# A change to a kernel

A Trainium2 kernel in raw Bass. Each change is traced through the code before it is run; then its result is given, and at the end why.

## The inputs

From the reference program:

~~~python
kernel_name = 'mk_seq_preln_d1_jaxref_r4_ef20d3'
_drawn_inputs = setup_inputs
def setup_inputs(seed: int=0):
    np.random.seed(seed)
    _w = jnp.asarray
    def _L0_attn_setup():
        import jax, jax.numpy as jnp
        import numpy as np
        B, L, DM, ED, N, R, K = (2, 256, 256, 512, 16, 64, 4)
        key = jax.random.key(seed)
        ks = jax.random.split(key, 8)
        s = 0.02
        x = jax.random.normal(ks[0], (B, L, DM), jnp.float32)
        in_proj_w = jax.random.normal(ks[1], (2 * ED, DM), jnp.float32) * s
        conv_w = jax.random.normal(ks[2], (ED, 1, K), jnp.float32) * 0.3
        x_proj_w = jax.random.normal(ks[3], (R + 2 * N, ED), jnp.float32) * s
        dt_proj_w = jax.random.normal(ks[4], (ED, R), jnp.float32) * R ** (-0.5)
        dt_proj_b = jax.random.uniform(ks[5], (ED,), jnp.float32, minval=-4.6, maxval=-2.3)
        A_log = jnp.log(jnp.tile(jnp.arange(1, N + 1, dtype=jnp.float32), (ED, 1)))
        D = jnp.ones((ED,), jnp.float32)
        out_proj_w = jax.random.normal(ks[6], (DM, ED), jnp.float32) * s
        return dict(x=x, in_proj_w=in_proj_w, conv_w=conv_w, x_proj_w=x_proj_w, dt_proj_w=dt_proj_w, dt_proj_b=dt_proj_b, A_log=A_log, D=D, out_proj_w=out_proj_w)
    _L0_attn_in = _L0_attn_setup()
    def _L0_ffn_setup():
        import jax, jax.numpy as jnp
        import numpy as np
        D_MODEL = 256
        EXPERT_DIM = 128
        N_EXPERTS = 8
        TOP_K = 2
        def _sq_relu(h):
            return jnp.square(jax.nn.relu(h))
        key = jax.random.key(seed)
        ks = jax.random.split(key, 6)
        s = 0.02
        x = jax.random.normal(ks[0], (2, 512, D_MODEL), dtype=jnp.float32)
        Ws1 = jax.random.normal(ks[1], (D_MODEL, EXPERT_DIM), dtype=jnp.float32) * s
        Ws2 = jax.random.normal(ks[2], (EXPERT_DIM, D_MODEL), dtype=jnp.float32) * s
        W1 = jax.random.normal(ks[3], (N_EXPERTS, D_MODEL, EXPERT_DIM), dtype=jnp.float32) * s
        W2 = jax.random.normal(ks[4], (N_EXPERTS, EXPERT_DIM, D_MODEL), dtype=jnp.float32) * s
        Wr = jax.random.normal(ks[5], (D_MODEL, N_EXPERTS), dtype=jnp.float32) * s
        return {'x': x, 'Ws1': Ws1, 'Ws2': Ws2, 'W1': W1, 'W2': W2, 'Wr': Wr}
    _L0_ffn_in = _L0_ffn_setup()
    _d = {'L0_attn_x': _L0_attn_in['x'], 'L0_attn_in_proj_w': _L0_attn_in['in_proj_w'], 'L0_attn_conv_w': _L0_attn_in['conv_w'], 'L0_attn_x_proj_w': _L0_attn_in['x_proj_w'], 'L0_attn_dt_proj_w': _L0_attn_in['dt_proj_w'], 'L0_attn_dt_proj_b': _L0_attn_in['dt_proj_b'], 'L0_attn_A_log': _L0_attn_in['A_log'], 'L0_attn_D': _L0_attn_in['D'], 'L0_attn_out_proj_w': _L0_attn_in['out_proj_w'], 'L0_ffn_Ws1': _L0_ffn_in['Ws1'], 'L0_ffn_Ws2': _L0_ffn_in['Ws2'], 'L0_ffn_W1': _L0_ffn_in['W1'], 'L0_ffn_W2': _L0_ffn_in['W2'], 'L0_ffn_Wr': _L0_ffn_in['Wr']}
    _x0 = _d['L0_attn_x']
    _d['L0_attn_x'] = jax.random.normal(jax.random.fold_in(jax.random.key(seed), 1), (8, 1024, 256), dtype=_x0.dtype)
    del _x0
    return _d
def setup_inputs(seed=0):
    import zlib
    import numpy as np
    out = dict(_drawn_inputs(seed))
    spreads = {'L0_attn_D': (1.0, 0.2)}
    factors = {}
    for name, (base, spread) in spreads.items():
        noise = np.random.default_rng([zlib.crc32(name.encode()), seed]).standard_normal(out[name].shape)
        drawn = base * np.exp(spread * noise) if base else spread * noise
        out[name] = jnp.asarray(drawn.astype(out[name].dtype))
    for name, factor in factors.items():
        out[name] = (out[name] * factor).astype(out[name].dtype)
    return out
~~~

## The kernel

This version passes the check below. Parts that the changes do not touch are left out, as marked.

~~~python
from contextlib import ExitStack
import concourse.bass as bass
from concourse import mybir
F32 = mybir.dt.float32
I32 = mybir.dt.int32
ALU = mybir.AluOpType
ACT = mybir.ActivationFunctionType
P = 128
# ... lines 9 to 21 stand in the diff
        for s in range(steps):
            for stage, off, i in places.get(s, ()):
                if 0 <= c + off < n_chunks and (stage, c + off, i) not in at:
                    at[stage, c + off, i] = len(at)
    return at
def mamba_moe(nc, x, in_wT, conv_w, x_wT, dt_wT, dt_b, A_log, D, out_wT, Ws1, Ws2, W1, W2, Wr, out):
    NB, L, DM = x.shape
    ED = out_wT.shape[0]
    N = A_log.shape[1]
    K = conv_w.shape[2]
    R = dt_wT.shape[0]
    F = Ws1.shape[1]
    NE = Wr.shape[1]
    G = ED // P
    KD = DM // P
    TB = CH // P
    HV = L // CH
    NQ = NB * HV
    FX = R + 2 * N
    Q = 2
    KT = P // Q
    J = CH // P
    NP = N // Q
    S = G * NP
    DR, HR, XR, BR, UR = 4, 4, 6, 12, 2
    assert HV == 2 and KD == 2 and FX == 96 and N == 16 and F == P and G == 4 and S == 32
    x_v = x.rearrange("b (h t p) d -> (b h) p t d", h=HV, p=P)
# ... lines 49 to 55 stand in the diff
    with ExitStack() as ctx:
        def sb(name, shape, dt=F32):
            return ctx.enter_context(nc.sbuf_tensor(name, shape, dt))
        def pb(name, cols=512):
            return ctx.enter_context(nc.psum_tensor(name, [P, cols], F32))
        def sem(name):
            return ctx.enter_context(nc.semaphore(name))
# ... lines 63 to 70 left out
        w_s1 = sb("w_s1", [P, KD, F])
        w_s2 = sb("w_s2", [P, DM])
        w_r = sb("w_r", [P, KD, NE])
        ident = sb("ident", [P, P])
# ... lines 75 to 88 left out
        xp = sb("xp", [P, G, K - 1 + CH])
        xc = sb("xc", [P, XR, CH])
        gate = [sb(f"gate{i}", [P, TB, ED]) for i in range(2)]
        dbc = sb("dbc", [FX + 1, CH])
# ... lines 93 to 98 left out
        hs = sb("hs", [P, HR, Q, CH])
        hlast = sb("hlast", [P, G, N])
        ygT = sb("ygT", [P, G, CH])
# ... lines 102 to 108 left out
        x2n = sb("x2n", [P, TB, DM])
        x2T = sb("x2T", [P, KD, CH])
        hT = x2n[:, :, :].rearrange("p t d -> p (t d)")[:, 0:CH]
# ... lines 112 to 118 stand in the diff
        BX = [pb("BX0", Q * CH), pb("BX1", Q * CH)]
        Y = [pb("Y0"), pb("Y1")]
        PA, PB = pb("PA"), pb("PB")
        def bank_of(stage, c, i):
            if (stage, c, i) in a_use:
                return PA, a_use[stage, c, i], s_pa, s_pa_out
            return PB, b_use[stage, c, i], s_pb, s_pb_out
        s_win, s_wt, s_x, s_xr = sem("s_win"), sem("s_wt"), sem("s_x"), sem("s_xr")
# ... lines 127 to 134 stand in the diff
        s_halo, s_xp, s_tap, s_xc, s_gate, s_abs, s_ex, s_ln, s_u, s_xcd, s_bd = (
            sem("s_halo"), sem("s_xp"), sem("s_tap"), sem("s_xc"), sem("s_gate"), sem("s_abs"), sem("s_ex"), sem("s_ln"), sem("s_u"),
            sem("s_xcd"), sem("s_bd"))
        s_res, s_st2, s_mv2, s_ve2, s_rs2, s_neg2, s_sh2, s_xn2 = (
            sem("s_res"), sem("s_st2"), sem("s_mv2"), sem("s_ve2"), sem("s_rs2"), sem("s_neg2"), sem("s_sh2"),
            sem("s_xn2"))
        s_max, s_ist, s_gap, s_ge, s_den, s_prob, s_relu, s_h = (
# ... lines 142 to 147 left out
        def pe_bx(e, k):
# ... lines 149 to 154 left out
            if g == 0:
                e.wait_ge(s_bd, NP * c + p + 1)
            slot = (NP * c + p) % BR
            for j in range(J):
                for q in range(Q):
                    rows = slice(q * KT, (q + 1) * KT)
# ... lines 161 to 183 stand in the diff
            e.wait_ge(s_pa_out, a_use["trc", c, kk])
            for t in range(TB):
                mm = e.transpose(PA[:, t * P:(t + 1) * P], xt[:, t, kk * P:(kk + 1) * P], ident[:, :])
            mm.then_inc(s_pa, 1)
        def pe_xp(e, c, g):
            e.wait_ge(s_pa_out, max(a_use["xp", c, g], a_use["trc", c, 1] + 1))
            for kk in range(KD):
                mm = e.matmul(PA[:, :], w_in[:, kk, g * P:(g + 1) * P], xnT[:, kk, :], start=(kk == 0),
                              stop=(kk == KD - 1))
            mm.then_inc(s_pa, 1)
        def pe_z(e, c, t):
            bank, n, done, out = bank_of("z", c, t)
            e.wait_ge(out, n)
            for kk in range(KD):
                mm = e.matmul(bank[:, :], xnT[:, kk, t * P:(t + 1) * P], w_in[:, kk, ED:2 * ED], start=(kk == 0),
                              stop=(kk == KD - 1))
            mm.then_inc(done, 1)
        def pe_dbc(e, c, part):
            if part == 0:
                e.wait_ge(s_pa_out, a_use["dbc", c, 0])
            for g in (2 * part, 2 * part + 1):
                e.wait_ge(s_xc, G * c + g + 1)
                mm = e.matmul(PA[0:FX, :], w_x[:, g, :], xc[:, (G * c + g) % XR, :], start=(g == 0), stop=(g == G - 1))
            if part:
                mm.then_inc(s_pa, 1)
        def pe_bt(e, c):
            e.wait_ge(s_pa_out, max(a_use["bt", c, 0], a_use["dbc", c, 0] + 1))
            for j in range(J):
                mm = e.transpose(PA[:, j * FX:(j + 1) * FX], dbc[0:FX, j * P:(j + 1) * P], ident[0:FX, 0:FX])
            mm.then_inc(s_pa, 1)
        def pe_dt(e, c, g):
            e.wait_ge(s_pb_out, b_use["dt", c, g])
            e.wait_ge(s_pa_out, a_use["dbc", c, 0] + 1)
            e.matmul(PB[:, :], w_dt[:, g * P:(g + 1) * P],
                     dbc[:, :].rearrange("f (j q t) -> f q j t", j=J, q=Q), start=True, stop=True).then_inc(s_pb, 1)
        def pe_ut(e, c, g):
            bank, n, done, out = bank_of("ut", c, g)
            e.wait_ge(out, n)
            e.wait_ge(s_u, G * c + g + 1)
            for j in range(J):
# ... lines 224 to 238 stand in the diff
            if t2:
                mm.then_inc(s_pb, 1)
        def pe_otr(e, c, kk):
            e.wait_ge(s_pb_out, b_use["otr", c, kk])
            e.wait_ge(s_xn2, c + 1)
            for t in range(TB):
                mm = e.transpose(PB[:, t * P:(t + 1) * P], x2n[:, t, kk * P:(kk + 1) * P], ident[:, :])
            mm.then_inc(s_pb, 1)
        def pe_logits(e, c):
            e.wait_ge(s_pb_out, max(b_use["lg", c, 0], b_use["otr", c, 1] + 1))
            for t in range(TB):
                for kk in range(KD):
                    mm = e.matmul(PB[:, t * NE:(t + 1) * NE], x2T[:, kk, t * P:(t + 1) * P], w_r[:, kk, :],
# ... lines 252 to 328 stand in the diff
                        pe_bx(e, k + 2)
            e.wait_ge(s_any, 1)
            e.matmul(PA[0:1, 0:1], any_p[:, :], ones[:, :], start=True, stop=True).then_inc(s_any, 1)
        def act_exp(e, k):
            c, i = divmod(k, S)
# ... lines 334 to 341 left out
        def act_norm(e, c):
            e.wait_ge(s_sh, c + 1)
            for t in range(TB):
                ins = e.activation(xt[:, t, :], xt[:, t, :], ACT.Identity, bias=shift[:, t:t + 1], scale=rstd[:, t:t + 1])
            ins.then_inc(s_xn, 1)
# ... lines 347 to 354 stand in the diff
                e.wait_ge(s_xp, G * c)
                e.wait_ge(s_pa_out, a_use["xp", c - 1, G - 1] + 1)
            if c % HV == 0:
                e.activation(xp[:, :, 0:K - 1], halo0[:, :, :], ACT.Copy).then_inc(s_halo, 1)
            else:
                e.activation(xp[:, :, 0:K - 1], xp[:, :, CH:CH + K - 1], ACT.Copy).then_inc(s_halo, 1)
        def act_xp(e, c, g):
            e.wait_ge(s_halo, c + 1)
            e.wait_ge(s_pa, a_use["xp", c, g] + 1)
            e.activation(xp[:, g, K - 1:], PA[:, :], ACT.Copy).then_inc(s_xp, 1)
            e.wait_ge(s_xp, G * c + g + 1)
            e.activation(PA[:, :], PA[:, :], ACT.Copy, scale=w_conv[:, g, K - 1:K]).then_inc(s_tap, 1)
        def act_z(e, c, t):
            bank, n, done, out = bank_of("z", c, t)
            e.wait_ge(done, n + 1)
            if t == 0 and c >= 2:
                e.wait_ge(s_pb, b_use["yt", c - 2, G - 1] + 1)
            e.activation(gate[c % 2][:, t, :], bank[:, :], ACT.Copy).then_inc(out, 1)
        def act_silu(e, c):
            e.wait_ge(s_pa_out, a_use["xp", c, G - 1] + 1)
# ... lines 375 to 382 stand in the diff
            e.wait_ge(s_pa, a_use["dbc", c, 0] + 1)
            if on(c - 1):
                e.wait_ge(s_pa, a_use["bt", c - 1, 0] + 1)
                e.wait_ge(s_pb, b_use["dt", c - 1, G - 1] + 1)
                e.wait_ge(s_cst, 16 * Q * c)
            e.activation(dbc[0:FX, :].rearrange("f (j q t) -> f q j t", j=J, q=Q),
                         PA[0:FX, :].rearrange("f (q j t) -> f q j t", j=J, q=Q), ACT.Copy).then_inc(s_pa_out, 1)
        def act_softplus(e, c, g):
# ... lines 391 to 393 left out
            if m >= UR:
                _, n, done, _ = bank_of("ut", *divmod(m - UR, G))
# ... lines 396 to 401 left out
        def act_skip(e, c, g):
            m = G * c + g
            e.wait_ge(s_u, m + 1)
            e.wait_ge(s_pa, a_use["dbc", c, 0] + 1)
            v = xc[:, m % XR, :]
            e.activation(v, v, ACT.Copy, scale=d_skip[:, g:g + 1]).then_inc(s_xcd, 1)
        def act_ut(e, c, g):
            bank, n, done, out = bank_of("ut", c, g)
            e.wait_ge(done, n + 1)
# ... lines 411 to 424 stand in the diff
                                   scale=rstd2[:, t:t + 1])
            ins.then_inc(s_xn2, 1)
# ... lines 427 to 516 stand in the diff
            h = c % HV
            e.wait_ge(s_bx, k + 1)
            e.wait_ge(s_y, max(0, k - HR + 1))
            if h:
                e.wait_ge(s_hl, S * (c // HV) + i + 1)
# ... lines 522 to 536 left out
        def dve_tap(e, c, g, kk):
# ... lines 538 to 542 left out
                e.wait_ge(s_tap, (K - 1) * m + kk + 1)
            if kk < K - 2:
# ... lines 545 to 551 stand in the diff
            e.wait_ge(s_res, 2 * c + kk + 1)
            for t in (2 * kk, 2 * kk + 1):
# ... lines 554 to 587 left out
        def dve_gate(e, c, g):
            m = G * c + g
            part = gate[c % 2][:, :, g * P:(g + 1) * P]
            e.wait_ge(s_y, S * c + NP * (g + 1))
            e.wait_ge(s_gate, c + 1)
            e.tensor_tensor(part, part, Y[m % 2][:, :].rearrange("p (t c) -> p t c", t=TB), ALU.mult).then_inc(s_gm, 1)
        def dve_residual(e, c, kk):
# ... lines 595 to 598 left out
            e.wait_ge(s_pb_out, b_use["res", c, kk] + 1)
            e.nop().then_inc(s_res, 1)
        def dve_top(e, c):
            e.wait_ge(s_pb, b_use["lg", c, 0] + 1)
            e.wait_ge(s_gap, c)
# ... lines 604 to 622 stand in the diff
            dve_stats(e, 0)
            e.wait_ge(s_wt, 16 * 10)
# ... lines 625 to 658 stand in the diff
                    if on(c + 1):
                        if s in (3, 4, 5):
# ... lines 661 to 682 stand in the diff
            e.tensor_scalar(flag[:, :], PA[0:1, 0:1], 1.0, None, ALU.min).then_inc(s_flag, 1)
        def pool_times_c(e, k):
            c, i = divmod(k, S)
            g, p = divmod(i, NP)
            e.wait_ge(s_scan, Q * (k + 1))
            if c % HV == 0:
                e.tensor_copy(hlast[:, g, Q * p:Q * p + Q], hs[:, k % HR, :, CH - 1]).then_inc(s_hl, 1)
# ... lines 690 to 697 stand in the diff
            e.wait_ge(s_xc, m + 1)
            e.tensor_tensor(u[:, m % UR, :].rearrange("p (j q t) -> p q j t", j=J, q=Q),
                            delta[:, g, :].rearrange("p (q j t) -> p q j t", j=J, q=Q),
                            xc[:, m % XR, :].rearrange("p (q j t) -> p q j t", j=J, q=Q), ALU.mult).then_inc(s_u, 1)
# ... lines 702 to 725 left out
        def gpsimd(e):
# ... lines 727 to 736 left out
            e.nop().then_inc(s_const, 1)
            pool_rstd(e, 0)
            for c in range(-1, NQ + 1):
                for s in range(S):
# ... lines 741 to 761 stand in the diff
                e.wait_ge(s_pa, a_use["trc", c - 1, 1] + 1)
            e.dma_start(xt[:, :, :], x_v[c]).then_inc(s_x, 16)
        def sp_c(e, c):
            e.wait_ge(s_pa_out, a_use["dbc", c, 0] + 1)
# ... lines 766 to 778 left out
        def sp_xr(e, c):
            if on(c - 1):
                e.wait_ge(s_out, 16 * c)
            e.dma_start(x1[:, :, :], x_v[c]).then_inc(s_xr, 16)
        def sp_x2(e, c):
# ... lines 784 to 789 stand in the diff
            sp_x(e, 0)
            e.dma_start(w_in[:, :, :], in_wT.rearrange("(k p) e -> p k e", p=P)).then_inc(s_win, 16)
            e.dma_start(w_conv[:, :, :], conv_w.rearrange("(g p) o k -> p g (o k)", p=P)).then_inc(s_wt, 16)
            e.dma_start(a_log[:, :, :], A_log.rearrange("(g p) n -> p g n", p=P)).then_inc(s_wt, 16)
            e.dma_start(w_x[:, :, :], x_wT.rearrange("(g p) f -> p g f", p=P)).then_inc(s_wt, 16)
            e.dma_start(w_dt[0:R, :], dt_wT).then_inc(s_wt, 16)
            e.dma_start(w_dt[FX:FX + 1, :], dt_b.rearrange("(o e) -> o e", o=1)).then_inc(s_wt, 16)
            e.dma_start(d_skip[:, :], D.rearrange("(g p) -> p g", p=P),
                        allow_slow_non_contiguous=True).then_inc(s_wt, 16)
            e.dma_start(w_out[:, :, :], out_wT.rearrange("(g p) d -> p g d", p=P)).then_inc(s_wt, 16)
            e.dma_start(w_s1[:, :, :], Ws1.rearrange("(k p) f -> p k f", p=P)).then_inc(s_wt, 16)
            e.dma_start(w_s2[:, :], Ws2).then_inc(s_wt, 16)
# ... lines 802 to 819 stand in the diff
        wr1 = cb[:, :, :].rearrange("p n t -> p (n t)")[:, 0:NE * KD * F].rearrange("p (e k f) -> p e k f", e=NE, k=KD)
        wr2 = cb[:, :, :].rearrange("p n t -> p (n t)")[:, NE * KD * F:NE * KD * F + NE * DM].rearrange(
            "p (e d) -> p e d", e=NE)
        def routed_sync(e):
            e.wait_ge(s_out, 16 * NQ)
# ... lines 825 to 927 left out
~~~

## The check

Each version is built for the chip and then run in the instruction-level simulator with its race detector on. The run must end, and the outputs must be finite and agree with the reference within bounds. A version can fail by a data race, a semaphore race, a deadlock, NaN or inf, wrong values, a read of memory that it has not written, or a refusal by the build. The simulator fills memory that was never written with NaN and refuses most reads of bytes that still belong to an earlier tile.

## Change 1, to the kernel above

~~~diff
--- before.py
+++ after.py
@@ -9,13 +9,13 @@
 CH = 512
 EPS = 1e-5
 EXPS = "natural_log_exp_and_others"
-BANK_A = {0: [("trc", 1, 1)], 1: [("ut", 0, 1)], 2: [("xp", 1, 0)], 6: [("xp", 1, 1)], 10: [("ut", 0, 2)],
-          11: [("xp", 1, 2)], 15: [("xp", 1, 3)], 19: [("ut", 0, 3)], 20: [("z", 1, 3)], 22: [("dbc", 1, 0)],
-          26: [("bt", 1, 0)], 31: [("trc", 2, 0)]}
-BANK_B = {3: [("yt", -1, 3)], 4: [("dt", 0, 2)], 6: [("res", -1, 0)], 8: [("res", -1, 1)], 11: [("yt", 0, 0)],
-          12: [("dt", 0, 3)], 14: [("z", 1, 0)], 15: [("otr", -1, 0)], 16: [("otr", -1, 1)], 17: [("z", 1, 1)],
-          18: [("z", 1, 2)], 19: [("yt", 0, 1)], 21: [("lg", -1, 0)], 24: [("hr", -1, 0)], 25: [("dt", 1, 0)],
-          27: [("yt", 0, 2)], 28: [("ut", 1, 0)], 29: [("dt", 1, 1)], 30: [("o", -1, 0)], 31: [("o", -1, 1)]}
+BANK_A = {0: [("o", -2, 0)], 2: [("xp", 1, 0)], 6: [("xp", 1, 1)], 10: [("xp", 1, 2)], 14: [("xp", 1, 3)],
+          18: [("ut", 0, 3)], 20: [("dbc", 1, 0)], 22: [("bt", 1, 0)], 28: [("yt", 0, 2)], 29: [("hr", -1, 0)],
+          30: [("trc", 2, 0)], 31: [("trc", 2, 1)]}
+BANK_B = {1: [("o", -2, 1)], 3: [("ut", 0, 1)], 4: [("dt", 0, 2)], 6: [("yt", -1, 3)], 7: [("z", 1, 0)],
+          8: [("z", 1, 1)], 9: [("dt", 0, 3)], 11: [("ut", 0, 2)], 13: [("z", 1, 2)],
+          15: [("z", 1, 3)], 16: [("res", -1, 0)], 19: [("res", -1, 1)], 22: [("dt", 1, 0)], 24: [("ut", 1, 0), ("yt", 0, 0)],
+          25: [("yt", 0, 1)], 26: [("otr", -1, 0)], 27: [("otr", -1, 1)], 28: [("lg", -1, 0)], 30: [("dt", 1, 1)]}
 def bank_uses(places, n_chunks, steps, before):
     at = {u: i for i, u in enumerate(before)}
     for c in range(-1, n_chunks + 2):
@@ -49,7 +49,7 @@
     out_v = out.rearrange("b (h t p) d -> (b h) p t d", h=HV, p=P)
     c_dram = nc.dram_tensor("c_scratch", (HV, N, CH), F32, kind="Internal").ap()
     x2_dram = nc.dram_tensor("x2_scratch", (NQ, P, KD, CH), F32, kind="Internal").ap()
-    a_use = bank_uses(BANK_A, NQ, S, [("trc", 0, 0)])
+    a_use = bank_uses(BANK_A, NQ, S, [("trc", 0, 0), ("trc", 0, 1)])
     b_use = bank_uses(BANK_B, NQ, S, [])
     def on(c):
         return 0 <= c < NQ
@@ -112,7 +112,8 @@
         top8 = sb("top8", [P, TB, 8])
         gap = sb("gap", [P, TB])
         gap_e = sb("gap_e", [P, TB])
-        is_top = sb("is_top", [P, TB, NE])
+        is_top = sb("is_top", [P, NQ, TB, NE])
+        den = sb("den", [P, NQ, TB])
         prob = sb("prob", [P, NQ, TB, NE])
         any_p = sb("any_p", [P, 1])
         flag = sb("flag", [1, 1], I32)
@@ -127,8 +128,8 @@
         s_cst, s_cb, s_x2o, s_out = sem("s_cst"), sem("s_cb"), sem("s_x2o"), sem("s_out")
         s_const, s_ident, s_aneg, s_mask, s_wdt = (sem("s_const"), sem("s_ident"), sem("s_aneg"), sem("s_mask"),
                                                    sem("s_wdt"))
-        s_da, s_bx, s_scan, s_hl, s_hc, s_y, s_y0, s_gm = (sem("s_da"), sem("s_bx"), sem("s_scan"), sem("s_hl"),
-                                                           sem("s_hc"), sem("s_y"), sem("s_y0"), sem("s_gm"))
+        s_da, s_bx, s_scan, s_hl, s_hm, s_hc, s_y, s_gm = (sem("s_da"), sem("s_bx"), sem("s_scan"), sem("s_hl"),
+                                                           sem("s_hm"), sem("s_hc"), sem("s_y"), sem("s_gm"))
         s_pa, s_pa_out, s_pb, s_pb_out = sem("s_pa"), sem("s_pa_out"), sem("s_pb"), sem("s_pb_out")
         s_st, s_mv, s_ve, s_rs, s_neg, s_sh, s_xn = (sem("s_st"), sem("s_mv"), sem("s_ve"), sem("s_rs"),
                                                      sem("s_neg"), sem("s_sh"), sem("s_xn"))
@@ -161,23 +162,17 @@
                     mm = e.matmul(BX[k % 2][:, q * CH + j * P:q * CH + (j + 1) * P], uT[rows, g, j, :],
                                   bd[rows, slot, j, :, :].rearrange("p t q -> p (t q)"), start=True, stop=True)
             mm.then_inc(s_bx, 1)
-        def pe_skip(e, c, g):
-            m = G * c + g
-            e.wait_ge(s_gm, max(0, m - 1))
-            e.wait_ge(s_xcd, m + 1)
-            for t in range(TB):
-                mm = e.matmul(Y[m % 2][:, t * P:(t + 1) * P], xc[:, m % XR, t * P:(t + 1) * P], ident[:, :],
-                              is_transpose=True, start=(t == 0), stop=False, skip_group_check=True)
-            mm.then_inc(s_y0, 1)
         def pe_sum(e, k):
             c, i = divmod(k, S)
             g, p = divmod(i, NP)
             e.wait_ge(s_hc, k + 1)
+            if p == 0:
+                e.wait_ge(s_gm, max(0, G * c + g - 1))
             for q in range(Q):
                 for t in range(TB):
                     mm = e.matmul(Y[(G * c + g) % 2][:, t * P:(t + 1) * P], hs[:, k % HR, q, t * P:(t + 1) * P],
-                                  ident[:, :], is_transpose=True, start=False, stop=(p == NP - 1 and q == Q - 1),
-                                  skip_group_check=True)
+                                  ident[:, :], is_transpose=True, start=(p == 0 and q == 0 and t == 0),
+                                  stop=(p == NP - 1 and q == Q - 1), skip_group_check=True)
             mm.then_inc(s_y, 1)
         def pe_trc(e, c, kk):
             e.wait_ge(s_xn, c + 1)
@@ -224,15 +219,17 @@
                 mm = e.transpose(bank[:, j * P:(j + 1) * P], u[:, (G * c + g) % UR, j * P:(j + 1) * P], ident[:, :])
             mm.then_inc(done, 1)
         def pe_yt(e, c, g):
-            e.wait_ge(s_pb_out, b_use["yt", c, g])
+            bank, n, done, out = bank_of("yt", c, g)
+            e.wait_ge(out, n)
             e.wait_ge(s_gm, G * c + g + 1)
             for t in range(TB):
-                mm = e.transpose(PB[:, t * P:(t + 1) * P], gate[c % 2][:, t, g * P:(g + 1) * P], ident[:, :])
-            mm.then_inc(s_pb, 1)
+                mm = e.transpose(bank[:, t * P:(t + 1) * P], gate[c % 2][:, t, g * P:(g + 1) * P], ident[:, :])
+            mm.then_inc(done, 1)
         def pe_out(e, c, t):
             kk, t2 = divmod(t, 2)
             if t2 == 0:
                 e.wait_ge(s_pb_out, max(b_use["res", c, kk], b_use["yt", c, G - 1] + 1))
+                e.wait_ge(s_pa_out, a_use["yt", c, 2] + 1)
             for g in range(G):
                 mm = e.matmul(PB[:, t2 * DM:(t2 + 1) * DM], ygT[:, g, t * P:(t + 1) * P], w_out[:, g, :],
                               start=(g == 0), stop=(g == G - 1))
@@ -252,77 +249,81 @@
                                   start=(kk == 0), stop=(kk == KD - 1))
             mm.then_inc(s_pb, 1)
         def pe_hidden(e, c):
-            e.wait_ge(s_pb_out, b_use["hr", c, 0])
+            e.wait_ge(s_pa_out, a_use["hr", c, 0])
             for kk in range(KD):
-                mm = e.matmul(PB[:, :], w_s1[:, kk, :], x2T[:, kk, :], start=(kk == 0), stop=(kk == KD - 1))
-            mm.then_inc(s_pb, 1)
+                mm = e.matmul(PA[:, :], w_s1[:, kk, :], x2T[:, kk, :], start=(kk == 0), stop=(kk == KD - 1))
+            mm.then_inc(s_pa, 1)
         def pe_shared(e, c, kk):
-            e.wait_ge(s_pb_out, b_use["o", c, kk])
+            bank, n, done, out = bank_of("o", c, kk)
+            e.wait_ge(out, n)
             e.wait_ge(s_h, c + 1)
             for t2 in range(2):
                 t = 2 * kk + t2
-                mm = e.matmul(PB[:, t2 * DM:(t2 + 1) * DM], hT[:, t * P:(t + 1) * P], w_s2[:, :], start=True, stop=True)
-            mm.then_inc(s_pb, 1)
+                mm = e.matmul(bank[:, t2 * DM:(t2 + 1) * DM], hT[:, t * P:(t + 1) * P], w_s2[:, :], start=True,
+                              stop=True)
+            mm.then_inc(done, 1)
         def tensor(e):
             e.wait_ge(s_ident, 1)
             pe_trc(e, 0, 0)
-            for c in range(-1, NQ + 1):
+            pe_trc(e, 0, 1)
+            for c in range(-1, NQ + 2):
                 for s in range(S):
                     k = S * c + s
-                    if on(c) and s % NP == 1:
-                        pe_skip(e, c, s // NP)
-                    if on(c + 1):
-                        if s == 0:
-                            pe_trc(e, c + 1, 1)
-                            if c == -1:
-                                e.wait_ge(s_win, 16)
-                        if s in (2, 6, 11, 15):
-                            pe_xp(e, c + 1, (2, 6, 11, 15).index(s))
-                            if c == -1 and s == 15:
-                                e.wait_ge(s_wt, 16 * 10)
-                                e.wait_ge(s_wdt, 2)
-                                e.wait_ge(s_const, 7)
+                    if on(c - 2):
+                        if s in (0, 1):
+                            pe_shared(e, c - 2, s)
+                    if on(c - 1):
+                        if s == 6:
+                            pe_yt(e, c - 1, 3)
+                        if s in (16, 17):
+                            pe_out(e, c - 1, s - 16)
+                        if s in (19, 20):
+                            pe_out(e, c - 1, s - 17)
+                        if s in (26, 27):
+                            pe_otr(e, c - 1, s - 26)
+                        if s == 28:
+                            pe_logits(e, c - 1)
+                        if s == 29:
+                            pe_hidden(e, c - 1)
                     if on(c):
-                        if s == 1:
+                        if s == 3:
                             pe_ut(e, c, 1)
                         if s == 4:
                             pe_dt(e, c, 2)
-                        if s == 10:
+                        if s == 9:
+                            pe_dt(e, c, 3)
+                        if s == 11:
                             pe_ut(e, c, 2)
-                        if s in (11, 19, 27):
-                            pe_yt(e, c, s // NP - 1)
-                        if s == 12:
-                            pe_dt(e, c, 3)
-                        if s == 19:
+                        if s == 18:
                             pe_ut(e, c, 3)
                     if on(c + 1):
-                        if s in (14, 17, 18, 20):
-                            pe_z(e, c + 1, (14, 17, 18, 20).index(s))
-                        if s in (22, 23):
-                            pe_dbc(e, c + 1, s - 22)
-                        if s == 25:
+                        if c == -1 and s == 2:
+                            e.wait_ge(s_win, 16)
+                        if s in (2, 6, 10, 14):
+                            pe_xp(e, c + 1, s // 4)
+                        if s in (7, 8, 13, 15):
+                            pe_z(e, c + 1, (7, 8, 13, 15).index(s))
+                        if c == -1 and s == 20:
+                            e.wait_ge(s_wt, 16 * 10)
+                            e.wait_ge(s_wdt, 2)
+                            e.wait_ge(s_const, 7)
+                        if s in (20, 21):
+                            pe_dbc(e, c + 1, s - 20)
+                        if s == 22:
+                            pe_bt(e, c + 1)
                             pe_dt(e, c + 1, 0)
-                        if s == 26:
-                            pe_bt(e, c + 1)
+                        if s == 24:
+                            pe_ut(e, c + 1, 0)
+                    if on(c):
+                        if s in (24, 25):
+                            pe_yt(e, c, s - 24)
                         if s == 28:
-                            pe_ut(e, c + 1, 0)
-                        if s == 29:
+                            pe_yt(e, c, 2)
+                    if on(c + 1):
+                        if s == 30:
                             pe_dt(e, c + 1, 1)
-                    if on(c - 1):
-                        if s == 3:
-                            pe_yt(e, c - 1, G - 1)
-                        if 6 <= s <= 9:
-                            pe_out(e, c - 1, s - 6)
-                        if s in (15, 16):
-                            pe_otr(e, c - 1, s - 15)
-                        if s == 21:
-                            pe_logits(e, c - 1)
-                        if s == 24:
-                            pe_hidden(e, c - 1)
-                        if s in (30, 31):
-                            pe_shared(e, c - 1, s - 30)
-                    if s == 31 and on(c + 2):
-                        pe_trc(e, c + 2, 0)
+                    if s in (30, 31) and on(c + 2):
+                        pe_trc(e, c + 2, s - 30)
                     if 0 <= k - 2 < S * NQ:
                         pe_sum(e, k - 2)
                     if 0 <= k + 2 < S * NQ:
@@ -347,8 +348,7 @@
         def act_trc(e, c, kk):
             e.wait_ge(s_pa, a_use["trc", c, kk] + 1)
             if on(c - 1):
-                e.wait_ge(s_pa, a_use["z", c - 1, TB - 1] + 1)
-                e.wait_ge(s_pb, b_use["z", c - 1, TB - 2] + 1)
+                e.wait_ge(s_pb, b_use["z", c - 1, TB - 1] + 1)
             e.activation(xnT[:, kk, :], PA[:, :], ACT.Copy).then_inc(s_pa_out, 1)
         def act_halo(e, c):
             if on(c - 1):
@@ -375,8 +375,7 @@
             for g in range(G):
                 v = xc[:, (G * c + g) % XR, :]
                 e.activation(v, v, ACT.Silu).then_inc(s_xc, 1)
-            e.wait_ge(s_pa_out, a_use["z", c, TB - 1] + 1)
-            e.wait_ge(s_pb_out, b_use["z", c, TB - 2] + 1)
+            e.wait_ge(s_pb_out, b_use["z", c, TB - 1] + 1)
             e.activation(gate[c % 2][:, :, :], gate[c % 2][:, :, :], ACT.Silu).then_inc(s_gate, 1)
             e.preload_act_table_set(EXPS)
         def act_dbc(e, c):
@@ -411,14 +410,16 @@
             e.wait_ge(s_bx, max(0, S * (c - 1) + NP * (g + 1)))
             e.activation(uT[:, g, :, :], bank[:, :].rearrange("p (j e) -> p j e", j=J), ACT.Copy).then_inc(out, 1)
         def act_yt(e, c, g):
-            e.wait_ge(s_pb, b_use["yt", c, g] + 1)
+            bank, n, done, out = bank_of("yt", c, g)
+            e.wait_ge(done, n + 1)
             if on(c - 1):
                 e.wait_ge(s_pb, b_use["res", c - 1, 1] + 1)
-            e.activation(ygT[:, g, :], PB[:, :], ACT.Copy).then_inc(s_pb_out, 1)
+            e.activation(ygT[:, g, :], bank[:, :], ACT.Copy).then_inc(out, 1)
         def act_norm2(e, c):
             e.wait_ge(s_sh2, c + 1)
             e.wait_ge(s_res, 2 * (c + 1))
             if on(c - 1):
+                e.wait_ge(s_pa, a_use["o", c - 1, 0] + 1)
                 e.wait_ge(s_pb, b_use["o", c - 1, 1] + 1)
             for t in range(TB):
                 ins = e.activation(x2n[:, t, :], x1[:, t, :], ACT.Identity, bias=shift2[:, t:t + 1],
@@ -427,90 +428,92 @@
         def act_otr(e, c, kk):
             e.wait_ge(s_pb, b_use["otr", c, kk] + 1)
             if on(c - 1):
-                e.wait_ge(s_pb, b_use["hr", c - 1, 0] + 1)
+                e.wait_ge(s_pa, a_use["hr", c - 1, 0] + 1)
                 e.wait_ge(s_x2o, 16 * c)
             e.activation(x2T[:, kk, :], PB[:, :], ACT.Copy).then_inc(s_pb_out, 1)
         def act_gap(e, c):
             e.wait_ge(s_gap, c + 1)
             e.activation(gap_e[:, :], gap[:, :], ACT.Exp).then_inc(s_ge, 1)
             e.wait_ge(s_ge, c + 1)
-            e.wait_ge(s_ist, c + 1)
-            e.activation(PB[:, TB * NE:TB * NE + TB], gap_e[:, :], ACT.Identity, bias=1.0).then_inc(s_den, 1)
+            e.activation(den[:, c, :], gap_e[:, :], ACT.Identity, bias=1.0).then_inc(s_den, 1)
         def act_hidden(e, c):
-            e.wait_ge(s_pb, b_use["hr", c, 0] + 1)
-            e.activation(hT[:, :], PB[:, :], ACT.Relu).then_inc(s_pb_out, 1)
-            e.wait_ge(s_pb_out, b_use["hr", c, 0] + 1)
+            e.wait_ge(s_pa, a_use["hr", c, 0] + 1)
+            e.activation(hT[:, :], PA[:, :], ACT.Relu).then_inc(s_pa_out, 1)
+            e.wait_ge(s_pa_out, a_use["hr", c, 0] + 1)
             e.activation(hT[:, :], hT[:, :], ACT.Square).then_inc(s_h, 1)
         def scalar(e):
             e.preload_act_table_set(EXPS)
             e.wait_ge(s_ident, 1)
             act_norm(e, 0)
             act_trc(e, 0, 0)
+            act_trc(e, 0, 1)
             e.wait_ge(s_wt, 16 * 10)
             e.activation(a_neg[:, :, :], a_log[:, :, :], ACT.Exp).then_inc(s_aneg, 1)
             e.wait_ge(s_aneg, 1)
             e.activation(a_neg[:, :, :], a_neg[:, :, :], ACT.Copy, scale=-1.0).then_inc(s_aneg, 1)
             e.wait_ge(s_aneg, 2)
-            for c in range(-1, NQ + 1):
+            for c in range(-1, NQ + 2):
                 for s in range(S):
                     k = S * c + s
                     if 0 <= k + 3 < S * NQ:
                         act_exp(e, k + 3)
-                    if on(c + 1):
-                        if s == 0:
-                            act_trc(e, c + 1, 1)
-                            act_halo(e, c + 1)
-                        if s in (2, 6, 11, 15):
-                            act_xp(e, c + 1, (2, 6, 11, 15).index(s))
+                    if on(c - 1):
+                        if s == 6:
+                            act_yt(e, c - 1, 3)
+                        if s == 25:
+                            act_norm2(e, c - 1)
+                        if s in (26, 27):
+                            act_otr(e, c - 1, s - 26)
+                        if s == 29:
+                            act_hidden(e, c - 1)
+                        if s == 30:
+                            act_gap(e, c - 1)
                     if on(c):
-                        if s == 0:
+                        if s == 2:
                             act_skip(e, c, 0)
-                        if s == 1:
+                        if s == 3:
                             act_ut(e, c, 1)
-                            act_skip(e, c, 1)
                         if s == 4:
                             act_softplus(e, c, 2)
-                        if s == 7:
+                        if s == 5:
+                            act_skip(e, c, 1)
+                        if s == 9:
+                            act_softplus(e, c, 3)
+                        if s == 11:
+                            act_ut(e, c, 2)
                             act_skip(e, c, 2)
-                        if s == 10:
-                            act_ut(e, c, 2)
-                        if s == 12:
-                            act_softplus(e, c, 3)
-                        if s == 15:
+                        if s == 17:
                             act_skip(e, c, 3)
-                        if s == 19:
+                        if s == 18:
                             act_ut(e, c, 3)
-                        if s in (11, 19, 27):
-                            act_yt(e, c, s // NP - 1)
                     if on(c + 1):
-                        if s in (14, 17, 18, 20):
-                            act_z(e, c + 1, (14, 17, 18, 20).index(s))
-                        if s == 20:
+                        if s == 1:
+                            act_halo(e, c + 1)
+                        if s in (2, 6, 10, 14):
+                            act_xp(e, c + 1, s // 4)
+                        if s in (7, 8, 13, 15):
+                            act_z(e, c + 1, (7, 8, 13, 15).index(s))
+                        if s == 18:
                             act_silu(e, c + 1)
+                        if s == 21:
+                            act_dbc(e, c + 1)
+                        if s == 22:
+                            act_softplus(e, c + 1, 0)
+                        if s == 24:
+                            act_ut(e, c + 1, 0)
+                    if on(c):
+                        if s in (24, 25):
+                            act_yt(e, c, s - 24)
+                        if s == 28:
+                            act_yt(e, c, 2)
+                    if on(c + 1):
+                        if s == 30:
+                            act_softplus(e, c + 1, 1)
+                    if on(c + 2):
                         if s == 23:
-                            act_dbc(e, c + 1)
-                        if s == 25:
-                            act_softplus(e, c + 1, 0)
-                        if s == 28:
-                            act_ut(e, c + 1, 0)
-                        if s == 29:
-                            act_softplus(e, c + 1, 1)
-                    if on(c - 1):
-                        if s == 3:
-                            act_yt(e, c - 1, G - 1)
-                        if s == 13:
-                            act_norm2(e, c - 1)
-                        if s in (15, 16):
-                            act_otr(e, c - 1, s - 15)
-                        if s == 22:
-                            act_gap(e, c - 1)
-                        if s == 24:
-                            act_hidden(e, c - 1)
-                    if on(c + 2):
-                        if s == 29:
                             act_norm(e, c + 2)
-                        if s == 31:
-                            act_trc(e, c + 2, 0)
+                        if s in (30, 31):
+                            act_trc(e, c + 2, s - 30)
         def dve_scan(e, k):
             c, i = divmod(k, S)
             g, p = divmod(i, NP)
@@ -545,7 +548,7 @@
                 e.scalar_tensor_tensor(out=PA[:, :], in0=xp[:, g, kk:kk + CH], scalar=w_conv[:, g, kk:kk + 1],
                                        in1=PA[:, :], op0=ALU.mult, op1=ALU.add).then_inc(s_tap, 1)
             else:
-                e.wait_ge(s_y0, max(0, m - XR + 1))
+                e.wait_ge(s_hc, max(0, NP * (m - XR + 1)))
                 e.scalar_tensor_tensor(out=xc[:, m % XR, :], in0=xp[:, g, kk:kk + CH], scalar=w_conv[:, g, kk:kk + 1],
                                        in1=PA[:, :], op0=ALU.mult, op1=ALU.add).then_inc(s_pa_out, 1)
         def dve_stats2(e, c, kk):
@@ -604,19 +607,21 @@
             for t in range(TB):
                 e.max(top8[:, t, :], PB[:, t * NE:(t + 1) * NE]).then_inc(s_max, 1)
             e.wait_ge(s_max, TB * (c + 1))
-            e.tensor_tensor(is_top[:, :, :], PB[:, 0:TB * NE].rearrange("p (t n) -> p t n", t=TB),
-                            top8[:, :, 0:1].broadcast_to([P, TB, NE]), ALU.is_ge).then_inc(s_ist, 1)
-        def dve_prob(e, c):
-            e.wait_ge(s_den, c + 1)
-            e.wait_ge(s_ist, c + 1)
-            den = PB[:, TB * NE:TB * NE + TB].rearrange("p (t o) -> p t o", o=1)
-            e.scalar_tensor_tensor(out=prob[:, c, :, :], in0=den.broadcast_to([P, TB, NE]), scalar=1.0,
-                                   in1=is_top[:, :, :], op0=ALU.is_le, op1=ALU.mult).then_inc(s_pb_out, 1)
+            e.tensor_tensor(is_top[:, c, :, :], PB[:, 0:TB * NE].rearrange("p (t n) -> p t n", t=TB),
+                            top8[:, :, 0:1].broadcast_to([P, TB, NE]), ALU.is_ge).then_inc(s_pb_out, 1)
+        def dve_prob(e):
+            e.wait_ge(s_den, NQ)
+            e.wait_ge(s_pb_out, b_use["lg", NQ - 1, 0] + 1)
+            e.scalar_tensor_tensor(out=prob[:, :, :, :].rearrange("p q t n -> p (q t) n"),
+                                   in0=den[:, :, :].rearrange("p q (t o) -> p (q t) o", o=1).broadcast_to([P, NQ * TB, NE]),
+                                   scalar=1.0, in1=is_top[:, :, :, :].rearrange("p q t n -> p (q t) n"), op0=ALU.is_le,
+                                   op1=ALU.mult).then_inc(s_prob, 1)
         def dve_shared(e, c, kk):
-            e.wait_ge(s_pb, b_use["o", c, kk] + 1)
+            bank, n, done, out = bank_of("o", c, kk)
+            e.wait_ge(done, n + 1)
             e.wait_ge(s_xn2, c + 1)
             e.tensor_tensor(x1[:, 2 * kk:2 * kk + 2, :], x1[:, 2 * kk:2 * kk + 2, :],
-                            PB[:, :].rearrange("p (t d) -> p t d", t=2), ALU.add).then_inc(s_pb_out, 1)
+                            bank[:, :].rearrange("p (t d) -> p t d", t=2), ALU.add).then_inc(out, 1)
         def vector(e):
             e.wait_ge(s_ident, 1)
             e.tensor_tensor(mask[:, :], ident[:, 0:KT], ident[:, KT:2 * KT], ALU.add).then_inc(s_mask, 1)
@@ -625,34 +630,31 @@
             e.memset(w_dt[R:FX, :], 0.0).then_inc(s_wdt, 1)
             e.memset(dbc[FX:FX + 1, :], 1.0).then_inc(s_wdt, 1)
             e.wait_ge(s_mask, 1)
-            for c in range(-1, NQ + 1):
+            for c in range(-1, NQ + 2):
                 for s in range(S):
                     k = S * c + s
                     if on(c):
                         dve_scan(e, k)
-                    if s == 0 and on(c - 2):
-                        dve_shared(e, c - 2, 1)
+                    if on(c - 2):
+                        if s in (1, 2):
+                            dve_shared(e, c - 2, s - 1)
                     if on(c - 1):
                         if s == 2:
-                            dve_gate(e, c - 1, G - 1)
-                        if s == 8:
+                            dve_gate(e, c - 1, 3)
+                        if s == 18:
                             dve_residual(e, c - 1, 0)
-                        if s == 9:
+                        if s == 19:
                             dve_stats2(e, c - 1, 0)
-                        if s == 10:
+                        if s == 21:
                             dve_residual(e, c - 1, 1)
-                        if s == 11:
+                        if s == 22:
                             dve_stats2(e, c - 1, 1)
-                        if s == 22:
+                        if s == 29:
                             dve_top(e, c - 1)
-                        if s == 23:
-                            dve_prob(e, c - 1)
-                        if s == 31:
-                            dve_shared(e, c - 1, 0)
                     if on(c):
                         if s == 5:
                             dve_delta(e, c, 2)
-                        if s == 13:
+                        if s == 10:
                             dve_delta(e, c, 3)
                         if s in (10, 18, 26):
                             dve_gate(e, c, s // NP - 1)
@@ -661,22 +663,27 @@
                             dve_tap(e, c + 1, 0, s - 3)
                         if s in (7, 8, 9):
                             dve_tap(e, c + 1, 1, s - 7)
-                        if s in (12, 13, 14):
-                            dve_tap(e, c + 1, 2, s - 12)
-                        if s in (16, 17, 18):
-                            dve_tap(e, c + 1, 3, s - 16)
-                        if s == 26:
+                        if s in (11, 12, 13):
+                            dve_tap(e, c + 1, 2, s - 11)
+                        if s in (15, 16, 17):
+                            dve_tap(e, c + 1, 3, s - 15)
+                        if s == 23:
                             dve_delta(e, c + 1, 0)
                             dve_bd(e, c + 1, 0, 1)
-                        if s in (27, 28, 29):
-                            dve_bd(e, c + 1, 2 * (s - 27) + 1, 2 * (s - 27) + 3)
-                        if s == 30:
-                            dve_bd(e, c + 1, NP - 1, NP)
+                        if s == 24:
+                            dve_bd(e, c + 1, 1, 3)
+                        if s == 25:
+                            dve_bd(e, c + 1, 3, 5)
+                        if s == 26:
+                            dve_bd(e, c + 1, 5, 6)
+                        if s == 27:
+                            dve_bd(e, c + 1, 6, 8)
+                        if s == 31:
                             dve_delta(e, c + 1, 1)
-                    if s == 25 and on(c + 2):
+                    if s == 20 and on(c + 2):
                         dve_stats(e, c + 2)
-            dve_shared(e, NQ - 1, 1)
-            e.wait_ge(s_pb_out, b_use["lg", NQ - 1, 0] + 1)
+            dve_prob(e)
+            e.wait_ge(s_prob, 1)
             e.tensor_reduce(any_p[:, :], prob[:, :, :, :].rearrange("p q t n -> p (q t n)"),
                             mybir.AxisListType.X, ALU.max).then_inc(s_any, 1)
             e.wait_ge(s_any, 2)
@@ -690,8 +697,14 @@
                 e.wait_ge(s_hl, S * (c // HV) + i + 1)
             if g == 0 and p % 2 == 0:
                 e.wait_ge(s_cb, 16 * (NP // 2 * c + p // 2 + 1))
+            last = p == NP - 1
             e.tensor_tensor(hs[:, k % HR, :, :], hs[:, k % HR, :, :], cb[:, Q * p:Q * p + Q, :],
-                            ALU.mult).then_inc(s_hc, 1)
+                            ALU.mult).then_inc(s_hm if last else s_hc, 1)
+            if last:
+                e.wait_ge(s_hm, G * c + g + 1)
+                e.wait_ge(s_xcd, G * c + g + 1)
+                e.tensor_tensor(hs[:, k % HR, Q - 1, :], hs[:, k % HR, Q - 1, :], xc[:, (G * c + g) % XR, :],
+                                ALU.add).then_inc(s_hc, 1)
         def pool_u(e, c, g):
             m = G * c + g
             e.wait_ge(s_pb_out, b_use["dt", c, g] + 1)
@@ -741,21 +754,21 @@
                     k = S * c + s
                     if on(c):
                         pool_times_c(e, k)
-                        if s == 6:
+                        if s == 5:
                             pool_u(e, c, 2)
-                        if s == 14:
+                        if s == 10:
                             pool_u(e, c, 3)
                     if on(c - 1):
-                        if s == 12:
+                        if s == 23:
                             pool_rstd2(e, c - 1)
-                        if s == 22:
+                        if s == 29:
                             pool_gap(e, c - 1)
                     if on(c + 1):
-                        if s == 26:
+                        if s == 23:
                             pool_u(e, c + 1, 0)
-                        if s == 30:
+                        if s == 31:
                             pool_u(e, c + 1, 1)
-                    if s == 27 and on(c + 2):
+                    if s == 21 and on(c + 2):
                         pool_rstd(e, c + 2)
         def sp_x(e, c):
             if on(c - 1):
@@ -784,6 +797,7 @@
             e.wait_ge(s_pb_out, b_use["otr", c, 1] + 1)
             e.dma_start(x2_dram[c], x2T[:, :, :]).then_inc(s_x2o, 16)
         def sp_out(e, c):
+            e.wait_ge(s_pa_out, a_use["o", c, 0] + 1)
             e.wait_ge(s_pb_out, b_use["o", c, 1] + 1)
             e.dma_start(out_v[c], x1[:, :, :]).then_inc(s_out, 16)
         def sync(e):
@@ -802,18 +816,18 @@
             e.dma_start(w_r[:, :, :], Wr.rearrange("(k p) e -> p k e", p=P)).then_inc(s_wt, 16)
             for c in range(-1, NQ + 2):
                 for s in range(S):
-                    if s == 0 and on(c - 2):
-                        sp_out(e, c - 2)
                     if s == 1 and on(c):
                         sp_cb(e, c, 3)
-                    if s == 2 and on(c - 1):
+                    if s == 1 and on(c + 2):
+                        sp_x(e, c + 2)
+                    if s == 3 and on(c - 2):
+                        sp_out(e, c - 2)
+                    if s == 4 and on(c - 1):
                         sp_xr(e, c - 1)
-                    if s == 17 and on(c - 1):
+                    if s == 28 and on(c - 1):
                         sp_x2(e, c - 1)
-                    if s == 18 and on(c + 2):
-                        sp_x(e, c + 2)
                     if on(c + 1):
-                        if s == 23:
+                        if s == 22:
                             sp_c(e, c + 1)
                         if s in (26, 28, 30):
                             sp_cb(e, c + 1, (s - 26) // 2)
~~~

### Trace

1. Hunks in order.
- BANK_A/BANK_B are redrawn: `o` 0, `yt` 2 and `hr` use PA; all `z`, `ut` 1 and 2 use PB. `a_use` is seeded with both `trc` of chunk 0.
- `is_top` gains NQ; `den` moves from PB to SBUF.
- `s_y0` becomes `s_hm`. `pe_skip` goes; `pe_sum` gets start and the `s_gm` wait.
- `pe_yt`, `pe_hidden` and `pe_shared` change banks, `pe_out` gets a wait on `s_pa_out`; the PE schedule changes.
- ACT, DVE, Pool and SP get matching waits and steps. The tap waits on `s_hc`; `dve_prob` runs once; the skip is a Pool add.

2. Do the tables match PE order? The PA places are 0 `o`; 2, 6, 10, 14 `xp`; 18 `ut` 3; 20 `dbc`; 22 `bt`; 28 `yt` 2; 29 `hr`; 30 and 31 `trc`. PE issues these at the same steps, `dbc` over 20 and 21. For PB: 1, 3, 4, 6, 7, 8, 9, 11, 13, 15, 16-17, 19-20, 22, 24 (`ut`, then `yt`), 25 to 28, 30. In step 24 `pe_ut(e, c + 1, 0)` precedes `pe_yt(e, c, 0)`, the tuple's order. With `range(-1, NQ + 2)`, `o` of chunk 15 falls at c = 17. The counts agree.

3. Is each bank released before its next user? In PA, `o` 0 is freed by DVE at s=1, before `xp` 0 at s=2. The last taps run at 5, 9, 13 and 17, before 6, 10, 14 and 18. `ut` 3 is freed by ACT at 18, `dbc` at 21; `bt` feeds `dve_bd` through s=27, before `yt` 2 at 28. The release line inside `dve_bd` is left out, but the calls still cover 0-1, 1-3, 3-5, 5-6, 6-8. In PB, `o` 1 is freed at DVE s=2 before PE s=3; `dt` 2 by delta at 5 before 6; `dt` 3 at 10 before 11; `res` at 18 and 21 before 19 and 22; `dt` 0 at 23 before 24; `lg` at 29 before 30; `dt` 1 at 31 before the next `o`. No cycle appears.

4. The new skip. For k=7, `last` holds: the multiply increments `s_hm` to 1, Pool waits `s_hm` 1 and `s_xcd` 1, adds xc slot 0 into hs slot 3, and raises `s_hc` to 8. `pe_sum(7)` waits for 8. Could `s_hc` be met early? Each k contributes exactly one increment from Pool, and the last p's comes from the add. For k=511 the waits are 64 and 64, and `s_hc` reaches 512. Both operands are SBUF fp32 of shape [P, 512], legal for Pool; hs and xc share the time order that the removed transpose used. Adding to one q suffices, since both q are summed.

5. Who gives `s_xcd` in time? `act_skip` runs at s = 2, 5, 11, 17; Pool needs it at 7, 15, 23, 31. Its `s_u` values come from `pool_u` at 23 and 31 of the earlier trip, then 5 and 10. Each precedes, so Pool is never held by its own later instruction.

6. The xc ring. `e.wait_ge(s_hc, max(0, NP * (m - XR + 1)))`: m=6 asks for 8, which is the add of m=0, the last reader of slot 0. For chunk c+1, g=3, at DVE s=17 the value is 32c+16, given by k=32c+15, whose scan is behind it on DVE.

7. `pe_skip` carried the Y wait. Now `if p == 0` waits `s_gm` for m-1: m=2 asks 1, gate 0 having left Y[0]. For m=4c+1 at PE s=10 the value 4c comes from gate 3 at DVE s=2. As to the accumulate state, the first transpose has start with t=0; the other three column blocks find cleared bits and overwrite, then q=1 and later p add. That matches the Trainium skill's PSUM page: first_mm clears the bank's bits, and fp32 transposes set them.

8. Buffers whose guards moved.
- xnT: the last reader is `z` 3 at PE s=15, and `act_trc` waits for it; the xp matmuls precede it on PE.
- gate: `act_z` waits `yt` 3 of c-2 on PB at s=6; `yt` 2 on PA was issued earlier on PE, whose matmuls complete in program order by the TensorE page.
- ygT: `act_yt` waits `res` 1 of c-1; `pe_out` waits PA `yt` 2 as well as PB `yt` 3.
- hT and x2n: `act_norm2` waits both `o` uses; `act_hidden` follows `hr`, which follows `otr` on PE.
- x2T: `pe_logits` at 28 waits for `otr` 1 ahead of `pe_hidden` at 29.

9. x1 and xt. `sp_out` waits both banks and is issued at s=3; `sp_xr` at s=4 waits `s_out`. `sp_x(c + 2)` at s=1 waits PE's `trc` 1 of c+1, issued at s=31 of the trip before. Stats at 20, rstd at 21 and norm at 23 follow in order.

10. Does losing `dve_prob` per chunk free `gap` too early? Formerly the `lg` release followed `s_den`. Now `pool_gap(c)` could meet ACT's Exp read of chunk c-1. Yet `pe_logits(c)` waits for `act_otr(c, 1)`, which ACT issues after `act_gap(c-1)`, and that function itself waits `s_ge`. So the Exp is complete. `top8` keeps `e.wait_ge(s_gap, c)`.

11. The batched `dve_prob` waits `s_den` for NQ and the last `lg` release. Every `den[:, c, :]` and `is_top[:, c]` is written for c 0 to 15; the views are 64 by 8. `e.wait_ge(s_prob, 1)` closes the reduce. Does another instruction increment `s_prob`? No printed one does; the routed lines are left out. SBUF grows by 1920 + 256 bytes; the total cannot be formed.

12. The bd ring. With BR=12, bd(c+1, 4) at DVE s=25 replaces bd(c, 0), last read by bx 32c+24 at PE s=22. p=7 at s=27 needs bx 32c+27, PE s=25, which needs scan 32c+25. No wait is backward. Deltas at 23, 31, 5 and 10 precede exps at 29, 5, 13 and 21, so that order holds too.

13. The final any matmul on PA follows DVE's last `dve_shared`, through `s_any`.

14. Weighing: no printed line yields a fault. The riskiest access is Pool's new add of xc into hs; `s_hm`, `s_xcd` and the tap's `s_hc` wait close it. The residue is unseen uses of `s_prob` and space. The forecast is a pass.

Verdict before the run: it passes the check (chance of passing: 77 in 100).

### Result

The version passed the check. It also gave the right result on a Trainium2 chip.

## Why change 1 passed

A near version deadlocked:

~~~text
DeadlockException: Deadlock detected!
simulate(): machine quiescent with 42 timeline(s) still parked — deadlock:
  core 0 I-105: parked on SemWait { wait: SyncWait { sync_type: semaphore, id: 122, ant_name: Some("s_pa_out"), wait_mode: sem_ge_imm, wait_value: Some(26), wait_reg: None }, receive_overhead_ns: 0 }
  core 0 I-14736: parked on SemWait { wait: SyncWait { sync_type: semaphore, id: 124, ant_name: Some("s_pb_out"), wait_mode: sem_ge_imm, wait_value: Some(28), wait_reg: None }, receive_overhead_ns: 29 }
[cut]
~~~

From that version to this one:

~~~diff
--- before.py
+++ after.py
@@ -14,6 +14,6 @@
           30: [("trc", 2, 0)], 31: [("trc", 2, 1)]}
 BANK_B = {1: [("o", -2, 1)], 3: [("ut", 0, 1)], 4: [("dt", 0, 2)], 6: [("yt", -1, 3)], 7: [("z", 1, 0)],
-          8: [("z", 1, 1)], 9: [("dt", 0, 3)], 11: [("ut", 0, 2)], 12: [("yt", 0, 0)], 13: [("z", 1, 2)],
-          15: [("z", 1, 3)], 16: [("res", -1, 0)], 19: [("res", -1, 1)], 22: [("dt", 1, 0)], 24: [("ut", 1, 0)],
+          8: [("z", 1, 1)], 9: [("dt", 0, 3)], 11: [("ut", 0, 2)], 13: [("z", 1, 2)],
+          15: [("z", 1, 3)], 16: [("res", -1, 0)], 19: [("res", -1, 1)], 22: [("dt", 1, 0)], 24: [("ut", 1, 0), ("yt", 0, 0)],
           25: [("yt", 0, 1)], 26: [("otr", -1, 0)], 27: [("otr", -1, 1)], 28: [("lg", -1, 0)], 30: [("dt", 1, 1)]}
 def bank_uses(places, n_chunks, steps, before):
@@ -295,12 +295,6 @@
                         if s == 11:
                             pe_ut(e, c, 2)
-                        if s == 12:
-                            pe_yt(e, c, 0)
                         if s == 18:
                             pe_ut(e, c, 3)
-                        if s == 25:
-                            pe_yt(e, c, 1)
-                        if s == 28:
-                            pe_yt(e, c, 2)
                     if on(c + 1):
                         if c == -1 and s == 2:
@@ -321,4 +315,10 @@
                         if s == 24:
                             pe_ut(e, c + 1, 0)
+                    if on(c):
+                        if s in (24, 25):
+                            pe_yt(e, c, s - 24)
+                        if s == 28:
+                            pe_yt(e, c, 2)
+                    if on(c + 1):
                         if s == 30:
                             pe_dt(e, c + 1, 1)
@@ -483,14 +483,8 @@
                             act_ut(e, c, 2)
                             act_skip(e, c, 2)
-                        if s == 12:
-                            act_yt(e, c, 0)
                         if s == 17:
                             act_skip(e, c, 3)
                         if s == 18:
                             act_ut(e, c, 3)
-                        if s == 25:
-                            act_yt(e, c, 1)
-                        if s == 28:
-                            act_yt(e, c, 2)
                     if on(c + 1):
                         if s == 1:
@@ -508,4 +502,10 @@
                         if s == 24:
                             act_ut(e, c + 1, 0)
+                    if on(c):
+                        if s in (24, 25):
+                            act_yt(e, c, s - 24)
+                        if s == 28:
+                            act_yt(e, c, 2)
+                    if on(c + 1):
                         if s == 30:
                             act_softplus(e, c + 1, 1)
~~~

The tightest place is `act_yt`, which waits `e.wait_ge(s_pb, b_use["res", c - 1, 1] + 1)` before it frees its bank. PE raises that count at s=20, in `pe_out`. The passing version issues `yt` 0 at s=24 with `if s in (24, 25):` on both queues, after `res`, and `("yt", 0, 0)` follows `("ut", 1, 0)` in `BANK_B`.

The near version had `if s == 12:` on PE and ACT. For chunk 0 the guard `if on(c - 1):` skips the wait. For chunk 1, ACT waits for `res` of chunk 0, whose second half is PB use 31, so for `s_pb` 32. PE is at s=13 in `pe_z`, whose bank is PB use 28: it waits for `s_pb_out` 28, the release of `yt` (1, 0), use 27. ACT holds that release. Each waits for the other.

The message prints `s_pb_out` with 28, which fits; I-14736 is likely that wait. `s_pa_out` 26 is `dbc` of chunk 2 plus one, likely a bystander in `sp_c`. ACT's own wait is in the cut part.

The rule comes from the code: an in-order queue must not wait for a later instruction of an engine that its own release holds up.

The trace in hindsight. The forecast was right. Step 3 supplied most of the bank-release order and said "No cycle appears", but it did not test the wait inside `act_yt`. Step 8 named that wait ("`act_yt` waits `res` 1 of c-1") and closed it as protection of ygT, without setting s=20 on PE against s=24 and 25 on ACT. That comparison is what separates this version from the near one, so the deciding risk was only half closed. Step 14 ranked the Pool add as riskiest; its lines do hold. Step 3's `dve_bd` release, step 10's `pool_gap` and step 12's BX reuse rested on left-out lines. The result settles the doubts about space and other uses of `s_prob`.

To carry over. When a schedule change moves an instruction that frees a shared PSUM bank, list every other wait ahead of that release, and check for a chunk past the first guard that its producer is issued before the bank's next user on the producing queue.
